# A change to a kernel

A Trainium2 kernel in raw Bass. Each change is traced through the code before it is run; then its result is given, and at the end why.

## The inputs

The reference program's inputs, by name, type and shape:

~~~text
L0_attn_resid_pre: float32 [4, 1024, 256]
L0_attn_W_Q: float32 [16, 256, 128]
L0_attn_W_K: float32 [16, 256, 128]
L0_attn_W_V: float32 [16, 256, 128]
L0_attn_W_O: float32 [16, 128, 256]
L0_attn_b_Q: float32 [16, 128]
L0_attn_b_K: float32 [16, 128]
L0_attn_b_V: float32 [16, 128]
L0_attn_b_O: float32 [256]
L0_ffn_wq_gate: int32 [704, 256]
L0_ffn_s_gate: float32 [704]
L0_ffn_wq_up: int32 [704, 256]
L0_ffn_s_up: float32 [704]
L0_ffn_wq_down: int32 [256, 704]
L0_ffn_s_down: float32 [256]
~~~

## The kernel

This version passes the check below. Parts that the changes do not touch are left out, as marked.

~~~python
from contextlib import ExitStack
import concourse.bass as bass
from concourse import mybir
ALU = mybir.AluOpType
ACT = mybir.ActivationFunctionType
AX_X = mybir.AxisListType.X
F32 = mybir.dt.float32
F32R = mybir.dt.float32r
BF16 = mybir.dt.bfloat16
I32 = mybir.dt.int32
P = 128
BATCH, SEQ, DM = 4, 1024, 256
HEADS, DH = 16, 128
HID = 704
TILES = SEQ // P
KD = DM // P
PAIRS = HEADS // 2
ITER_HEADS = 4
ITERS = HEADS // ITER_HEADS
SLOTS = ITER_HEADS * TILES
HALF = SEQ // 2
HT = -(-HID // P)
HT_AT = [min(P * t, HID - P) for t in range(HT)]
EPS_LN = 1e-5
EPS_ATTN = 1e-6
ZERO_POINT = 128.0
SCORE_SCALE = float(DH) ** -0.5
QKV_W = KD * 3 * 2 * DH
WO_W = 2 * DM
W_CHUNK = WO_W
W_CHUNKS = (QKV_W + WO_W) // W_CHUNK
GU_W = KD * 2 * HID
DN_W = HT * DM
BIAS_W = 2 * DH + 4
FIRST_SLOT = 5
CHUNKS = [-(-(i + 1) // 4) for i in range(TILES)]
CHUNKS_BEFORE = [sum(CHUNKS[:i]) for i in range(TILES)]
HEAD_CHUNKS = sum(CHUNKS)
ITER_CHUNKS = HEAD_CHUNKS * ITER_HEADS
ITER_PAIRS = SLOTS // 2
ITER_PJ = 4 * ITER_HEADS
ITER_WS = 2 * W_CHUNKS
LAST_SLOT = FIRST_SLOT + SLOTS - 1
ITER_VP = 2 * ITER_HEADS
SCORE_RING, TP_RING, RAW_RING, VRAW_RING, GU_RING, ACC_RING, Y_RING = 2, 2, 2, 1, 2, 4, 1
WS_RING, FW_RING = 2, 4
E_RING = 4
def chunks_until(tile):
    return (tile // TILES) * HEAD_CHUNKS + CHUNKS_BEFORE[tile % TILES] + CHUNKS[tile % TILES]
def tile_chunks(tile):
    blocks = tile % TILES + 1
    at = chunks_until(tile) - CHUNKS[tile % TILES]
    return [(at + c, 4 * c, min(4, blocks - 4 * c)) for c in range(CHUNKS[tile % TILES])]
def pj_at(slot, last):
    if slot < 0 or slot % TILES >= 4 or (last and slot >= SLOTS - TILES):
        return None
    head = slot // TILES + 1
    return 4 * head + slot % TILES, head, slot % TILES
def vp_at(slot, last):
    if slot < 0 or slot % TILES not in (4, 6) or (last and slot >= SLOTS // 2):
        return None
    head = slot // TILES
    pair, unit = head // 2 + 1, 2 * (head % 2) + (slot % TILES - 4) // 2
    return 4 * pair + unit, pair, unit
def build(nc, x, w_attn, biases, bo, rope_cos, rope_sin, mask, w_gu, w_dn, s_gu, s_dn, ident, out):
    with ExitStack() as ctx:
        def sb(name, shape, dt=F32):
            return ctx.enter_context(nc.sbuf_tensor(name, shape, dt))
        def ps(name, shape, dt=F32):
            return ctx.enter_context(nc.psum_tensor(name, shape, dt))
        def sem(name):
            return ctx.enter_context(nc.semaphore(name))
        xt = sb("xt", [P, 2, KD, SEQ], F32R)
        acc = sb("acc", [P, TILES, DM])
        cos_t = sb("cos_t", [P, SEQ])
        sin_t = sb("sin_t", [P, SEQ])
# ... lines 77 to 79 left out
        qk = sb("qk", [P, 2, 2, 2, SEQ], F32R)
        wt = sb("wt", [P, 2, 2, TILES, 2 * P], F32R)
        zt = sb("zt", [P, 2, 2, 2 * P], F32R)
        raw = sb("raw", [P, RAW_RING, HALF])
        swp = sb("swp", [P, RAW_RING, HALF])
        w_stage = sb("w_stage", [P, WS_RING, W_CHUNK])
        vraw = sb("vraw", [P, 2, 2 * DH])
        e_sb = sb("e_sb", [P, E_RING, SEQ])
        sg = sb("sg", [P, E_RING, SEQ], BF16)
        bias_sb = sb("bias_sb", [P, 2, BIAS_W])
        bo_sb = sb("bo_sb", [P, DM])
        sdn_sb = sb("sdn_sb", [P, DM])
        sgu_sb = sb("sgu_sb", [P, 2, HT])
        mask_sb = sb("mask_sb", [P, P], BF16)
        id_sb = sb("id_sb", [P, P])
        row_max = sb("row_max", [P, TILES])
        neg_max = sb("neg_max", [P, TILES])
        row_sum = sb("row_sum", [P, 2 * TILES])
        den = sb("den", [P, 2 * TILES])
        rinv = sb("rinv", [P, 2 * TILES])
        stats = sb("stats", [P, TILES, 6])
        mv = sb("mv", [P, TILES, 2])
        rstd = sb("rstd", [P, 2, TILES])
        xn = e_sb[:, :, :].rearrange("p a n -> p (a n)")[:, 0:TILES * DM].rearrange("p (t d) -> p t d", d=DM)
        v_flat = v_sb[:, :, :, :, :].rearrange("p a b t n -> p a (b t n)")
        qk_flat = qk[:, :, :, :, :].rearrange("p a b c n -> p a (b c n)")
        gu_hl = [x_[:, 0, 0:GU_W].rearrange("p (k m n) -> p k m n", k=KD, m=2) for x_ in (v_flat, qk_flat)]
        h_hl = [x_[:, 1, 0:HT * HALF].rearrange("p (h n) -> p h n", h=HT) for x_ in (qk_flat, v_flat)]
        dn_hl = [wt[:, 0, q, 1:1 + HT, :] for q in range(2)]
        fw_stage = [e_sb[:, 2, :], e_sb[:, 3, :], raw[:, :, :].rearrange("p a n -> p (a n)"),
                    swp[:, :, :].rearrange("p a n -> p (a n)")]
        fw = [(w_gu[:, HID * j:HID * (j + 1)], [gu_hl[q][:, j // 2, j % 2, :] for q in range(2)]) for j in range(2 * KD)]
        half_dn = DN_W // 2
        fw += [(w_dn[:, half_dn * j:half_dn * (j + 1)],
                [dn_hl[q][:, HT // 2 * j:HT // 2 * (j + 1), :].rearrange("p h n -> p (h n)") for q in range(2)])
               for j in range(2)]
        sc = ps("sc", [P, SCORE_RING, SEQ])
        tp = ps("tp", [P, TP_RING, 512])
        zp = ps("zp", [P, 512])
        mb = ps("mb", [P, 512])
# ... lines 120 to 123 left out
        ws_lo = sem("ws_lo")
# ... lines 125 to 133 left out
        xn_ready = sem("xn_ready")
        lt_ready = sem("lt_ready")
        lt_hi = sem("lt_hi")
        lt_lo = sem("lt_lo")
        pj_ready = sem("pj_ready")
        raw_ready = sem("raw_ready")
        swap_in = [sem(f"swap_in{k}") for k in range(RAW_RING)]
        parts_done = sem("parts_done")
        rot_done = sem("rot_done")
        qk_hi = sem("qk_hi")
        qk_lo = sem("qk_lo")
        vp_ready = sem("vp_ready")
        vraw_ready = sem("vraw_ready")
        v_hi = sem("v_hi")
        v_lo = sem("v_lo")
        score_ready = sem("score_ready")
        sign_ready = sem("sign_ready")
# ... lines 151 to 154 left out
        w_ready = sem("w_ready")
# ... lines 156 to 174 left out
        h_lo = sem("h_lo")
# ... lines 176 to 179 left out
        CONSTS = 7
        LN1_BANKS = (zp[:, :], mb[:, :])
        LN2_BANKS = (tp[:, 0, :], tp[:, 1, :])
        def w_target(ring, chunk, part):
            if chunk == W_CHUNKS - 1:
                return wo[:, ring, part].rearrange("p h n -> p (h n)")
            return wqkv[:, ring, part].rearrange("p k m n -> p (k m n)")[:, W_CHUNK * chunk:W_CHUNK * (chunk + 1)]
        def w_split_at(slot):
            if slot < FIRST_SLOT:
                return None
            for chunk, at in enumerate((8, 9, 15, 20)):
                if slot >= at and (slot - at) % (2 * TILES) == 0:
                    return (slot - at) // (2 * TILES), chunk
            return None
        def first_qk_bank(c):
            return sc[:, c // 2, 512 * (c % 2):512 * (c % 2 + 1)]
        def first_v_bank(unit):
            return zp if unit % 2 else mb
        def take_waits(eng):
            eng.sem_inc(passed, 1)
        block = ctx.enter_context(nc.Block())
        @block.sync
        def _(sp):
            for dst, src in ((id_sb[:, :], ident), (cos_t[:, :], rope_cos), (sin_t[:, :], rope_sin),
                             (bo_sb[:, :], bo),
                             (sdn_sb[:, :], s_dn), (sgu_sb[:, :, :], s_gu), (mask_sb[:, :], mask)):
                sp.dma_start(dst, src).then_inc(const_in, 16)
            def load_weights(n, m, chunk, ring):
                at, size = W_CHUNK * chunk, W_CHUNK
                sp.wait_ge(ws_lo, n + 1)
                src = w_attn[m:m + 1, :, at:at + size] if isinstance(m, int) else w_attn[bass.ds(m, 1), :, at:at + size]
                take_waits(sp)
                sp.dma_start(w_stage[:, ring, :], src.rearrange("a p n -> (a p) n")).then_inc(ws_in[ring], 16)
            def load_biases(m, ring):
                src = biases[m:m + 1, :, :] if isinstance(m, int) else biases[bass.ds(m, 1), :, :]
                sp.dma_start(bias_sb[:, ring, :], src.rearrange("a p n -> (a p) n")).then_inc(bias_in[ring], 16)
            for dst, s in ((xn, x_in), (acc[:, :, :], acc_in)):
                sp.dma_start(dst, x[0, :, :].rearrange("(t p) d -> p t d", p=P)).then_inc(s, 16)
            for m in range(2):
                load_biases(m, m)
                for chunk in range(W_CHUNKS):
                    load_weights(W_CHUNKS * m + chunk, m, chunk, chunk % WS_RING)
            def swap(n, c):
                sp.wait_ge(raw_ready, n + 1)
                sp.wait_ge(qk_lo, n + 1)
                r = c % RAW_RING
                for h in range(2):
                    sp.dma_start(swp[64 * h:64 * h + 64, r, :], raw[64 - 64 * h:128 - 64 * h, r, :])\
                        .then_inc(swap_in[r], 16)
            def slot(s, it, g, last):
                pj = pj_at(s - 1, last)
                if pj:
                    swap(it * ITER_PJ + pj[0], pj[2])
                ws = w_split_at(s + 2)
                if ws and not (last and s + 2 > LAST_SLOT):
                    k, chunk = ws
                    m = k if last else g * 2 + k + 2
                    if chunk == 0:
                        sp.wait_ge(raw_ready, it * ITER_PJ + 4 * (2 * k + 2))
                        take_waits(sp)
                        load_biases(m, k % 2)
                    load_weights(it * ITER_WS + W_CHUNKS * (k + 2) + chunk, m, chunk, chunk % WS_RING)
            with sp.Fori(0, BATCH) as b:
# ... lines 243 to 249 left out
                for s in range(FIRST_SLOT, LAST_SLOT + 1):
                    slot(s, b * ITERS + ITERS - 1, None, True)
                    if s == SLOTS + 1:
                        sp.wait_ge(tp_ready, b * ITERS * ITER_CHUNKS + ITERS * ITER_CHUNKS)
                        sp.wait_ge(sum_done, b * ITERS * SLOTS + ITERS * SLOTS + E_RING)
                        for n in range(FW_RING):
                            src = fw[n][0]
                            sp.dma_start(fw_stage[n][:, 0:src.shape[1]].bitcast(I32), src).then_inc(fw_in[n], 16)
                for n in range(FW_RING, len(fw)):
                    src = fw[n][0]
                    sp.wait_ge(fw_lo, b * len(fw) + n - FW_RING + 1)
                    sp.dma_start(fw_stage[n % FW_RING][:, 0:src.shape[1]].bitcast(I32), src).then_inc(fw_in[n % FW_RING], 16)
                x_next = x[bass.ds((b + 1) % BATCH, 1), :, :]
                sp.wait_ge(lt_ready, b * 8 + 8)
                sp.dma_start(xn, x_next.rearrange("a (t p) d -> p (a t) d", p=P)).then_inc(x_in, 16)
                for c in range(2):
                    sp.wait_ge(y_done, b * 4 + 2 * c + 2 + Y_RING)
                    take_waits(sp)
                    sp.dma_start(out[bass.ds(b, 1), HALF * c:HALF * (c + 1), :].rearrange("a (t p) d -> p (a t) d", p=P),
                                 acc[:, 4 * c:4 * c + 4, :]).then_inc(y_out, 16)
                sp.wait_ge(y_out, b * 32 + 32)
                take_waits(sp)
                sp.dma_start(acc[:, :, :], x_next.rearrange("a (t p) d -> p (a t) d", p=P)).then_inc(acc_in, 16)
            sp.wait_ge(y_out, 16 * 2 * BATCH)
            sp.wait_ge(x_in, 16 * (BATCH + 1))
            sp.wait_ge(acc_in, 16 * (BATCH + 1))
        @block.tensor
        def _(pe):
            def product(dst, stat, mov, start=True, stop=True, check=True):
                for n, (a, c) in enumerate(((0, 0), (0, 1), (1, 0))):
                    last = nc.tensor.matmul(dst, stat[a], mov[c], start=start and n == 0, stop=stop and n == 2,
                                            skip_group_check=not check)
                return last
            bank_user = [None]
            def wait_bank():
                if bank_user[0]:
                    pe.wait_ge(*bank_user[0])
            def project_qk(n, ring, h, c, bank=None):
                if bank is None:
                    wait_bank()
                    bank = mb[:, :]
                mat, half = 1 - c % 2, c // 2
                for k in range(KD):
                    last = product(bank, [wqkv[:, ring, q, k, mat, DH * h:DH * (h + 1)] for q in range(2)],
                                   [xt[:, q, k, HALF * half:HALF * (half + 1)] for q in range(2)], k == 0, k == KD - 1)
                last.then_inc(pj_ready, 1)
                bank_user[0] = (raw_ready, n + 1)
            def project_v(n, ring, unit, bank=None):
                if bank is None:
                    wait_bank()
                    bank = mb
                for j in range(2):
                    t = 2 * unit + j
                    for k in range(KD):
                        last = product(bank[:, 256 * j:256 * (j + 1)], [xt[:, q, k, P * t:P * (t + 1)] for q in range(2)],
                                       [wqkv[:, ring, q, k, 2, :] for q in range(2)], k == 0, k == KD - 1)
                last.then_inc(vp_ready, 1)
                bank_user[0] = (vraw_ready, n + 1)
            def scores(tile, it):
                head, i = tile // TILES, tile % TILES
                if i in (0, 4):
                    pe.wait_ge(qk_lo, it * ITER_PJ + 4 * head + i // 2 + 2 + RAW_RING)
                pe.wait_ge(negmax_ready, it * SLOTS + tile + 1)
                keys = P * (i + 1)
                for c in range(-(-keys // 512)):
                    n = max(256, min(512, keys - 512 * c))
                    last = product(sc[:, tile % 2, 512 * c:512 * c + n],
                                   [qk[:, head % 2, 1, q, P * i:P * (i + 1)] for q in range(2)],
                                   [qk[:, head % 2, 0, q, 512 * c:512 * c + n] for q in range(2)])
                last.then_inc(score_ready, 1)
            def transposes(tile, it):
                i = tile % TILES
                order = [i] + list(range(i)) if i % 2 else list(range(i + 1))
                pe.wait_ge(w_ready, it * SLOTS + tile + 1)
                for n, first, count in tile_chunks(tile):
                    pe.wait_ge(wt_lo, it * ITER_CHUNKS + n + 1)
                    for j in range(count):
                        k = order[first + j]
                        last = nc.tensor.transpose(tp[:, n % TP_RING, P * j:P * (j + 1)],
                                                   e_sb[:, tile % E_RING, P * k:P * (k + 1)], id_sb[:, :])
                    last.then_inc(tp_ready, 1)
            def weigh_values(pr, it):
                head, p = pr // 4, pr % 4
                pe.wait_ge(wt_lo, it * ITER_CHUNKS + chunks_until(2 * pr + 1) + TP_RING)
                if p == 0 and head % 2 == 0:
                    pe.wait_ge(v_lo, it * ITER_VP + 2 * head + 4 + VRAW_RING)
                pe.wait_ge(acc_done, it * ITER_PAIRS + pr + ACC_RING)
                for s in range(2 * p + 2):
                    key = 2 * p + 1 if s == 0 else s - 1
                    last = product(zp[:, 0:256], [v_sb[:, head // 2 % 2, q, key, DH * (head % 2):DH * (head % 2 + 1)] for q in range(2)],
                                   [wt[:, pr % 2, q, s, :] for q in range(2)], s == 0, s == 2 * p + 1)
                last.then_inc(z_ready, 1)
            def project_out(pr, it):
                head = pr // 4
                pe.wait_ge(z_lo, it * ITER_PAIRS + pr + 1)
                if pr % 8 == 0:
                    pe.wait_ge(ws_lo, it * ITER_WS + W_CHUNKS * (head // 2 + 1) + WS_RING)
                for j in range(2):
                    last = product(zp[:, 256 * j:256 * (j + 1)], [zt[:, pr % 2, q, P * j:P * (j + 1)] for q in range(2)],
                                   [wo[:, head // 2 % 2, q, head % 2, :] for q in range(2)])
                last.then_inc(wo_ready, 1)
            def slot(s, it, last):
                if s >= 1 and not (last and s - 1 >= SLOTS):
                    transposes(s - 1, it)
                if not (last and s + 2 >= SLOTS):
                    scores(s + 2, it)
                if s % 2 and s >= 3 and not (last and s - 3 >= SLOTS):
                    weigh_values((s - 3) // 2, it)
                if s % 2 == 0 and s >= 4 and not (last and s - 4 >= SLOTS):
                    project_out((s - 4) // 2, it)
                pj, vp = pj_at(s, last), vp_at(s, last)
                if pj:
                    n, head, c = pj
                    if c == 0 and head % 2 == 0:
                        pe.wait_ge(ws_lo, it * ITER_WS + W_CHUNKS * (head // 2 + 1) - 1 + WS_RING)
                    project_qk(it * ITER_PJ + n, head // 2 % 2, head % 2, c)
                if vp:
                    n, pair, unit = vp
                    if unit == 0:
                        pe.wait_ge(ws_lo, it * ITER_WS + W_CHUNKS * (pair + 1) - 1 + WS_RING)
                    project_v(it * ITER_VP + n, pair % 2, unit)
            def norm_transposes(ln, ns, banks):
                for n in ns:
                    half, k = n // KD, n % KD
                    if k == 0:
                        pe.wait_ge(xn_ready, ln * 2 + half + 1)
                    pe.wait_ge(lt_lo, ln * 4 + n + 1)
                    for j in range(4):
                        last = nc.tensor.transpose(banks[n % 2][:, P * j:P * (j + 1)],
                                                   xn[:, 4 * half + j, P * k:P * (k + 1)], id_sb[:, :])
                    last.then_inc(lt_ready, 1)
            def gate_up(u, b):
                c, h = u // HT, u % HT
                pe.wait_ge(h_ready, b * 2 * HT + u + 1)
                for m in range(2):
                    for k in range(KD):
                        last = product(sc[:, u % 2, 512 * m:512 * (m + 1)],
                                       [gu_hl[q][:, k, m, HT_AT[h]:HT_AT[h] + P] for q in range(2)],
                                       [xt[:, q, k, HALF * c:HALF * (c + 1)] for q in range(2)], k == 0, k == KD - 1)
                last.then_inc(gu_ready, 1)
# ... lines 390 to 404 left out
            with pe.Fori(0, BATCH) as b:
# ... lines 406 to 431 left out
                norm_transposes(b * 2 + 1, range(2 * KD), LN2_BANKS)
                pe.wait_ge(lt_lo, b * 8 + 8 + TP_RING)
                pe.wait_ge(fw_lo, b * len(fw) + 2 * KD)
                gate_up(0, b)
# ... lines 436 to 445 left out
        def _(act):
            def copy(dst, src):
                return nc.scalar.activation(dst, src, ACT.Copy)
            act.sem_inc(sum_done, E_RING)
            def weights_high(n, loads, pair_ring, chunk, ring):
                act.wait_ge(ws_in[ring], loads * 16)
                copy(w_target(pair_ring, chunk, 0), w_stage[:, ring, :]).then_inc(ws_hi, 1)
            for n in range(ITER_WS):
                weights_high(n, n // WS_RING + 1, n // W_CHUNKS, n % W_CHUNKS, n % WS_RING)
            act.wait_ge(const_in, 16 * CONSTS)
            def raw_out(n, c, head, bank=None):
                act.wait_ge(pj_ready, n + 1)
                act.wait_ge(rot_done, n + 1)
                at = 2 * DH + 2 * (head % 2) + c % 2
                nc.scalar.activation(raw[:, c % 2, :], mb[:, :] if bank is None else bank, ACT.Identity,
                                     bias=bias_sb[:, head // 2 % 2, at:at + 1]).then_inc(raw_ready, 1)
            def qk_high(n, c, ring):
                act.wait_ge(rot_done, n + 1 + RAW_RING)
                copy(qk[:, ring, c % 2, 0, HALF * (c // 2):HALF * (c // 2 + 1)], swp[:, c % 2, :]).then_inc(qk_hi, 1)
            def v_high(n, ring, unit):
                act.wait_ge(vraw_ready, n + 1)
                copy(v_sb[:, ring, 0, 2 * unit:2 * unit + 2, :], vraw[:, :, :]).then_inc(v_hi, 1)
            def signs(tile, it):
                keys = P * (tile % TILES + 1)
                act.wait_ge(sum_done, it * SLOTS + tile + 1)
                act.wait_ge(score_ready, it * SLOTS + tile + 1)
                nc.scalar.activation(sg[:, tile % E_RING, 0:keys], sc[:, tile % 2, 0:keys], ACT.Sign).then_inc(sign_ready, 1)
            def exps(tile, it):
                keys = P * (tile % TILES + 1)
                act.wait_ge(negmax_ready, it * SLOTS + tile + 1 + SCORE_RING)
                e = e_sb[:, tile % E_RING, 0:keys]
                nc.scalar.activation(e, e, ACT.Exp, bias=neg_max[:, tile % TILES:tile % TILES + 1]).then_inc(exp_ready, 1)
            def sums(tile, it):
                keys = P * (tile % TILES + 1)
                act.wait_ge(w_ready, it * SLOTS + tile + 1)
                nc.scalar.activation(sg[:, tile % E_RING, 0:keys], e_sb[:, tile % E_RING, 0:keys], ACT.Abs,
                                     accum_out=row_sum[:, tile % 16:tile % 16 + 1]).then_inc(sum_done, 1)
            def z_high(pr, it):
                act.wait_ge(z_ready, it * ITER_PAIRS + pr + 1)
                copy(zt[:, pr % 2, 0, :], zp[:, 0:256]).then_inc(z_hi, 1)
            def wt_high(tile, it):
                i = tile % TILES
                for n, first, count in tile_chunks(tile):
                    at = first + 1 - i % 2
                    act.wait_ge(tp_ready, it * ITER_CHUNKS + n + 1)
                    copy(wt[:, tile // 2 % 2, 0, at:at + count, P * (i % 2):P * (i % 2 + 1)],
                         tp[:, n % TP_RING, 0:P * count].rearrange("p (j n) -> p j n", n=P)).then_inc(wt_hi, 1)
            def slot(s, it, last):
                if s % 2 == 0 and s >= 4 and not (last and s - 4 >= SLOTS):
                    z_high((s - 4) // 2, it)
                pj = pj_at(s - 1, last)
                if pj:
                    n, head, c = pj
                    if c == 0 and head % 2 == 0:
                        act.wait_ge(bias_in[head // 2 % 2], it * 16 + 16 * (head // 4 + 1))
                    raw_out(it * ITER_PJ + n, c, head)
                if not (last and s >= SLOTS):
                    exps(s, it)
                if s >= 1 and not (last and s - 1 >= SLOTS):
                    wt_high(s - 1, it)
                    sums(s - 1, it)
                pj, vp = pj_at(s - 3, last), vp_at(s - 2, last)
                if pj:
                    n, head, c = pj
                    qk_high(it * ITER_PJ + n, c, head % 2)
                if not (last and s + 2 >= SLOTS):
                    signs(s + 2, it)
                if vp:
                    n, pair, unit = vp
                    v_high(it * ITER_VP + n, pair % 2, unit)
                ws = w_split_at(s)
                if ws:
                    k, chunk = ws
                    if chunk == W_CHUNKS - 1:
                        act.wait_ge(wo_ready, it * ITER_PAIRS + 8 * (k + 1))
                    n = W_CHUNKS * (k + 2) + chunk
                    weights_high(it * ITER_WS + n, it * (ITER_WS // WS_RING) + n // WS_RING + 1, k % 2, chunk, n % WS_RING)
            def ffn_weights_high(n, b):
                act.wait_ge(fw_in[n % FW_RING], b * (16 * len(range(n % FW_RING, len(fw), FW_RING))) + 16 * (n // FW_RING + 1))
                src, dst = fw[n]
                nc.scalar.activation(dst[0], fw_stage[n % FW_RING][:, 0:src.shape[1]].bitcast(I32), ACT.Copy,
                                     bias=-ZERO_POINT).then_inc(fw_hi, 1)
            def norm_root(ln):
                act.wait_ge(ln_var, ln + 1)
                nc.scalar.activation(rstd[:, 1, :], rstd[:, 0, :], ACT.Sqrt).then_inc(ln_std, 1)
            def norm_high(ln, ns, banks):
                for n in ns:
                    half, k = n // KD, n % KD
                    act.wait_ge(lt_ready, ln * 4 + n + 1)
                    copy(xt[:, 0, k, HALF * half:HALF * (half + 1)], banks[n % 2]).then_inc(lt_hi, 1)
            norm_root(0)
            norm_high(0, range(2 * KD), LN1_BANKS)
            with act.Fori(0, BATCH) as b:
# ... lines 539 to 560 left out
                def silu(u):
                    act.wait_ge(gu_ready, b * 2 * HT + u + 1)
                    act.wait_ge(h_ready, b * 2 * HT + u + 1)
                    nc.scalar.activation(raw[:, u % 2, :], sc[:, u % 2, 0:512], ACT.Silu,
                                         scale=sgu_sb[:, 0, u % HT:u % HT + 1]).then_inc(silu_ready, 1)
                silu(0)
                for u in range(2 * HT):
# ... lines 568 to 571 left out
                    if u == HT + 3:
                        norm_root(b * 2 + 2)
                    act.wait_ge(h_ready, b * 2 * HT + u + 1 + GU_RING)
                    copy(h_hl[0][:, u % HT, :], swp[:, u % 2, :]).then_inc(h_hi, 1)
                norm_high(b * 2 + 2, range(2, 4), LN1_BANKS)
        @block.vector
        def _(dve):
            def low(dst, whole, high):
                return nc.vector.tensor_tensor(dst, whole, high.bitcast(F32), ALU.subtract)
            for s, depth in ((negmax_ready, SCORE_RING), (wt_lo, TP_RING), (qk_lo, RAW_RING),
# ... lines 582 to 584 left out
            def norm_stats(ln, src):
                for t in range(TILES):
                    nc.vector.bn_stats(stats[:, t, :], src[:, t, :]).then_inc(ln_stat, 1)
                dve.wait_ge(ln_stat, ln * TILES + TILES)
                take_waits(dve)
                for t in range(TILES):
                    nc.vector.bn_aggr(mv[:, t, :], stats[:, t, :]).then_inc(ln_aggr, 1)
                dve.wait_ge(ln_aggr, ln * TILES + TILES)
                nc.vector.tensor_scalar(rstd[:, 0, :], mv[:, :, 1], EPS_LN, None, ALU.add).then_inc(ln_var, 1)
            def norm_scale(ln, src):
                dve.wait_ge(ln_std, ln + 1)
                nc.vector.reciprocal(rstd[:, 0, :], rstd[:, 1, :]).then_inc(ln_rstd, 1)
                dve.wait_ge(ln_rstd, ln + 1)
                for t in range(TILES):
                    last = nc.vector.tensor_scalar(xn[:, t, :], src[:, t, :], mv[:, t, 0:1], rstd[:, 0, t:t + 1],
                                                   ALU.subtract, ALU.mult)
                    if t % 4 == 3:
                        last.then_inc(xn_ready, 1)
            def norm_low(ln, banks):
                for n in range(2 * KD):
                    half, k = n // KD, n % KD
                    dve.wait_ge(lt_hi, ln * 4 + n + 1)
                    at = slice(HALF * half, HALF * (half + 1))
                    low(xt[:, 1, k, at], banks[n % 2], xt[:, 0, k, at]).then_inc(lt_lo, 1)
            def rotate_parts(swaps, c):
                dve.wait_ge(swap_in[c % 2], 32 * swaps)
                half = c // 2
                nc.vector.tensor_tensor(raw[:, c % 2, :], raw[:, c % 2, :], cos_t[:, HALF * half:HALF * (half + 1)], ALU.mult)
                nc.vector.tensor_tensor(swp[:, c % 2, :], swp[:, c % 2, :], sin_t[:, HALF * half:HALF * (half + 1)],
                                        ALU.mult).then_inc(parts_done, 1)
            def qk_low(n, c, ring):
                dve.wait_ge(qk_hi, n + 1)
                at = slice(HALF * (c // 2), HALF * (c // 2 + 1))
                low(qk[:, ring, c % 2, 1, at], swp[:, c % 2, :], qk[:, ring, c % 2, 0, at]).then_inc(qk_lo, 1)
            def v_bias(n, ring, bank=None):
                dve.wait_ge(vp_ready, n + 1)
                dve.wait_ge(v_lo, n + 1)
                for j in range(2):
                    last = nc.vector.tensor_tensor(vraw[:, j, :], (mb if bank is None else bank)[:, 256 * j:256 * (j + 1)], bias_sb[:, ring, 0:2 * DH], ALU.add)
                last.then_inc(vraw_ready, 1)
            def maxima(tile, it):
                i = tile % TILES
                n, keys, ring = it * SLOTS + tile, P * (i + 1), tile % E_RING
                dve.wait_ge(sign_masked, n + 1)
                take_waits(dve)
                nc.vector.tensor_tensor_reduce(e_sb[:, ring, 0:keys], sc[:, tile % 2, 0:keys], sg[:, ring, 0:keys],
                                               SCORE_SCALE, 0.0, ALU.mult, ALU.max, row_max[:, i:i + 1]).then_inc(abs_ready, 1)
            def negate(tile, it):
                i = tile % TILES
                dve.wait_ge(abs_ready, it * SLOTS + tile + 1)
                nc.vector.tensor_scalar(neg_max[:, i:i + 1], row_max[:, i:i + 1], -1.0, None, ALU.mult).then_inc(negmax_ready, 1)
            def denominators(pr, it):
                at = 2 * pr % 16
                dve.wait_ge(sum_done, it * SLOTS + 2 * pr + 2 + E_RING)
                nc.vector.tensor_scalar(den[:, at:at + 2], row_sum[:, at:at + 2], EPS_ATTN, None, ALU.add).then_inc(den_ready, 1)
            def reciprocals(pr, it):
                at = 2 * pr % 16
                dve.wait_ge(den_ready, it * ITER_PAIRS + pr + 1)
                nc.vector.reciprocal(rinv[:, at:at + 2], den[:, at:at + 2]).then_inc(rinv_ready, 1)
            def accumulate(pr, it):
                n, at = it * ITER_PAIRS + pr, 2 * pr % 16
                dve.wait_ge(rinv_ready, n + 1)
                dve.wait_ge(wo_ready, n + 1)
                dve.wait_ge(acc_done, n + 1)
                for j in range(2):
                    row = acc[:, 2 * (pr % 4) + j, :]
                    last = nc.vector.scalar_tensor_tensor(row, zp[:, 256 * j:256 * (j + 1)], rinv[:, at + j:at + j + 1], row,
                                                          ALU.mult, ALU.add)
                last.then_inc(acc_done, 1)
            def z_low(pr, it):
                dve.wait_ge(z_hi, it * ITER_PAIRS + pr + 1)
                low(zt[:, pr % 2, 1, :], zp[:, 0:256], zt[:, pr % 2, 0, :]).then_inc(z_lo, 1)
            def wt_low(tile, it):
                i = tile % TILES
                for n, first, count in tile_chunks(tile):
                    at = first + 1 - i % 2
                    dve.wait_ge(wt_hi, it * ITER_CHUNKS + n + 1)
                    hi, lo = [wt[:, tile // 2 % 2, q, at:at + count, P * (i % 2):P * (i % 2 + 1)] for q in range(2)]
                    low(lo, tp[:, n % TP_RING, 0:P * count].rearrange("p (j n) -> p j n", n=P), hi).then_inc(wt_lo, 1)
            def slot(s, it, last):
                projected_out = s % 2 == 0 and s >= 4 and not (last and s - 4 >= SLOTS)
                if projected_out:
                    z_low((s - 4) // 2, it)
                if s % 2 and s >= 5 and not (last and s - 5 >= SLOTS):
                    accumulate((s - 5) // 2, it)
                if not (last and s + 1 >= SLOTS):
                    maxima(s + 1, it)
                if projected_out:
                    denominators((s - 4) // 2, it)
                vp = vp_at(s - 1, last)
                if vp:
                    n, pair, unit = vp
                    if unit == 0:
                        dve.wait_ge(bias_in[pair % 2], it * 16 + 16 * (pair // 2 + 1))
                    v_bias(it * ITER_VP + n, pair % 2)
                if not (last and s + 1 >= SLOTS):
                    negate(s + 1, it)
                if projected_out:
                    reciprocals((s - 4) // 2, it)
                pj = pj_at(s - 2, last)
                if pj:
                    n, head, c = pj
                    rotate_parts(it * (ITER_PJ // 2) + n // 2 + 1, c)
                if s >= 1 and not (last and s - 1 >= SLOTS):
                    wt_low(s - 1, it)
                pj = pj_at(s - 3, last)
                if pj:
                    n, head, c = pj
                    qk_low(it * ITER_PJ + n, c, head % 2)
            def ffn_weights_low(n, b):
                dve.wait_ge(fw_hi, b * len(fw) + n + 1)
                src, dst = fw[n]
                nc.vector.scalar_tensor_tensor(dst[1], fw_stage[n % FW_RING][:, 0:src.shape[1]].bitcast(I32), ZERO_POINT,
                                               dst[0].bitcast(F32), ALU.subtract, ALU.subtract).then_inc(fw_lo, 1)
            dve.wait_ge(x_in, 16)
            norm_stats(0, xn)
            norm_scale(0, xn)
            norm_low(0, LN1_BANKS)
            with dve.Fori(0, BATCH) as b:
                dve.wait_ge(bias_in[0], b * 64 + 16)
                dve.wait_ge(y_done, b * 4 + Y_RING)
                v_bias(b * 32, 0, first_v_bank(0))
                for c in range(4):
                    rotate_parts(b * 32 + c // 2 + 1, c)
                    if c < 3:
                        v_bias(b * 32 + c + 1, 0, first_v_bank(c + 1))
                    qk_low(b * 64 + c, c, 0)
                maxima(0, b * ITERS)
                negate(0, b * ITERS)
                dve.wait_ge(acc_in, b * 16 + 16)
# ... lines 715 to 723 left out
                for s in range(FIRST_SLOT, LAST_SLOT + 1):
                    slot(s, b * ITERS + ITERS - 1, True)
                dve.wait_ge(acc_done, b * 64 + 64 + ACC_RING)
                for n in range(FW_RING):
                    ffn_weights_low(n, b)
# ... lines 729 to 733 left out
                def hidden(u):
                    dve.wait_ge(silu_ready, b * 2 * HT + u + 1)
                    dve.wait_ge(h_lo, b * 2 * HT + u + 1)
                    nc.vector.scalar_tensor_tensor(swp[:, u % 2, :], sc[:, u % 2, 512:1024], sgu_sb[:, 1, u % HT:u % HT + 1],
                                                   raw[:, u % 2, :], ALU.mult, ALU.mult).then_inc(h_ready, 1)
                def output(c):
                    dve.wait_ge(dn_ready, b * 2 + c + 1)
                    for j in range(2):
                        n = b * 4 + 2 * c + j
                        dve.wait_ge(y_done, n + 1)
                        for k in range(2):
                            last = nc.vector.tensor_tensor(vraw[:, k, :], tp[:, j, 256 * k:256 * (k + 1)], sdn_sb[:, :], ALU.mult)
                        last.then_inc(y_scaled, 1)
                        dve.wait_ge(y_scaled, n + 1)
                        rows = acc[:, 4 * c + 2 * j:4 * c + 2 * j + 2, :]
                        nc.vector.tensor_tensor(rows, rows, vraw[:, :, :], ALU.add).then_inc(y_done, 1)
                for u in range(HT + 2):
                    hidden(u)
# ... lines 752 to 757 left out
                        norm_scale(b * 2 + 2, xn)
                    hidden(u)
                norm_low(b * 2 + 2, LN1_BANKS)
                output(1)
        @block.gpsimd
        def _(pool):
            for s, depth in ((rot_done, RAW_RING), (v_lo, VRAW_RING), (h_lo, GU_RING), (ws_lo, WS_RING)):
                pool.sem_inc(s, depth)
            for r in range(2):
                for q in range(2):
                    nc.gpsimd.memset(wt[:, r, q, 0, 0:P].bitcast(F32), 0.0).then_inc(zero_done, 1)
            def weights_low(n, pair_ring, chunk, ring):
                pool.wait_ge(ws_hi, n + 1)
                nc.gpsimd.tensor_tensor(w_target(pair_ring, chunk, 1), w_stage[:, ring, :],
                                        w_target(pair_ring, chunk, 0).bitcast(F32), ALU.subtract).then_inc(ws_lo, 1)
            for n in range(ITER_WS):
                weights_low(n, n // W_CHUNKS, n % W_CHUNKS, n % WS_RING)
            pool.wait_ge(const_in, 16 * CONSTS)
            def mask_signs(tile, it):
                i = tile % TILES
                diag = sg[:, tile % E_RING, P * i:P * (i + 1)]
                pool.wait_ge(sign_ready, it * SLOTS + tile + 1)
                nc.gpsimd.tensor_tensor(diag, diag, mask_sb[:, :], ALU.mult).then_inc(sign_masked, 1)
            def rotate_add(n, c):
                pool.wait_ge(parts_done, n + 1)
                nc.gpsimd.tensor_tensor(swp[:, c % 2, :], swp[:, c % 2, :], raw[:, c % 2, :], ALU.add).then_inc(rot_done, 1)
            def v_low(n, ring, unit):
                pool.wait_ge(v_hi, n + 1)
                at = slice(2 * unit, 2 * unit + 2)
                nc.gpsimd.tensor_tensor(v_sb[:, ring, 1, at, :], vraw[:, :, :], v_sb[:, ring, 0, at, :].bitcast(F32),
                                        ALU.subtract).then_inc(v_lo, 1)
            def weights(tile, it):
                keys = P * (tile % TILES + 1)
                pool.wait_ge(exp_ready, it * SLOTS + tile + 1)
                e = e_sb[:, tile % E_RING, 0:keys]
                nc.gpsimd.tensor_tensor(e, e, sg[:, tile % E_RING, 0:keys], ALU.mult).then_inc(w_ready, 1)
            def slot(s, it, last):
                if not (last and s >= SLOTS):
                    weights(s, it)
                pj = pj_at(s - 2, last)
                if pj:
                    n, head, c = pj
                    rotate_add(it * ITER_PJ + n, c)
                vp = vp_at(s - 2, last)
                if vp:
                    n, pair, unit = vp
                    v_low(it * ITER_VP + n, pair % 2, unit)
                ws = w_split_at(s)
                if ws:
                    k, chunk = ws
                    n = W_CHUNKS * (k + 2) + chunk
                    weights_low(it * ITER_WS + n, k % 2, chunk, n % WS_RING)
                if not (last and s + 2 >= SLOTS):
                    mask_signs(s + 2, it)
            with pool.Fori(0, BATCH) as b:
# ... lines 813 to 824 left out
                for u in range(2 * HT):
                    pool.wait_ge(h_hi, b * 2 * HT + u + 1)
                    nc.gpsimd.tensor_tensor(h_hl[1][:, u % HT, :], swp[:, u % 2, :], h_hl[0][:, u % HT, :].bitcast(F32),
                                            ALU.subtract).then_inc(h_lo, 1)
def kernel(L0_attn_resid_pre, L0_attn_W_Q, L0_attn_W_K, L0_attn_W_V, L0_attn_W_O, L0_attn_b_Q, L0_attn_b_K, L0_attn_b_V,
           L0_attn_b_O, L0_ffn_wq_gate, L0_ffn_s_gate, L0_ffn_wq_up, L0_ffn_s_up, L0_ffn_wq_down, L0_ffn_s_down):
# ... lines 831 to 835 left out
    def by_pair(w, order):
        w = np.asarray(w)[:, :, order].reshape(PAIRS, 2, KD, P, DH)
        return w.transpose(0, 3, 2, 1, 4).reshape(PAIRS, P, KD, 2 * DH)
# ... lines 839 to 864 left out
    aps = [nc.dram_tensor(n, a.shape, mybir.dt.from_np(a.dtype), kind="ExternalInput").ap() for n, a in arrays.items()]
    out = nc.dram_tensor("out", (BATCH, SEQ, DM), F32, kind="ExternalOutput").ap()
# ... lines 867 to 869 left out
~~~

## The check

Each version is built for the chip and then run in the instruction-level simulator with its race detector on. The run must end, and the outputs must be finite and agree with the reference within bounds. A version can fail by a data race, a semaphore race, a deadlock, NaN or inf, wrong values, a read of memory that it has not written, or a refusal by the build. The simulator fills memory that was never written with NaN and refuses most reads of bytes that still belong to an earlier tile. The race detector takes semaphore waits and drains, with what follows from them, as order. Queue order serves between TensorE's matmuls and transposes, except in the row-tile case below; on another engine it does not order a compute instruction's write after an earlier compute instruction's read, whatever the distance. It also counts as data races, when nothing orders them, two engines on one PSUM bank and 32-partition quadrant, reads included; two matmuls from different row tiles of one tiling mode into one bank and quadrant; and two Pool instructions in which different Q7 cores both read or both write the same 16 partitions, the cores being counted from each operand's start partition. A wait on an engine's compute instruction covers its earlier compute instructions. Most reads of SBUF or PSUM bytes last written under another tensor's name are refused, padding included.

## Change 1, to the kernel above

~~~diff
--- before.py
+++ after.py
@@ -42,9 +42,10 @@
 ITER_WS = 2 * W_CHUNKS
 LAST_SLOT = FIRST_SLOT + SLOTS - 1
 ITER_VP = 2 * ITER_HEADS
-SCORE_RING, TP_RING, RAW_RING, VRAW_RING, GU_RING, ACC_RING, Y_RING = 2, 2, 2, 1, 2, 4, 1
+SCORE_RING, TP_RING, RAW_RING, VRAW_RING, GU_RING, ACC_RING, Y_RING = 2, 2, 3, 1, 2, 4, 1
 WS_RING, FW_RING = 2, 4
 E_RING = 4
+E_AT = [sum(P * (TILES - E_RING + 1 + r) for r in range(i)) for i in range(E_RING + 1)]
 def chunks_until(tile):
     return (tile // TILES) * HEAD_CHUNKS + CHUNKS_BEFORE[tile % TILES] + CHUNKS[tile % TILES]
 def tile_chunks(tile):
@@ -84,8 +85,8 @@
         swp = sb("swp", [P, RAW_RING, HALF])
         w_stage = sb("w_stage", [P, WS_RING, W_CHUNK])
         vraw = sb("vraw", [P, 2, 2 * DH])
-        e_sb = sb("e_sb", [P, E_RING, SEQ])
-        sg = sb("sg", [P, E_RING, SEQ], BF16)
+        e_sb = sb("e_sb", [P, E_AT[-1]])
+        sg = sb("sg", [P, E_AT[-1]], BF16)
         bias_sb = sb("bias_sb", [P, 2, BIAS_W])
         bo_sb = sb("bo_sb", [P, DM])
         sdn_sb = sb("sdn_sb", [P, DM])
@@ -100,14 +101,14 @@
         stats = sb("stats", [P, TILES, 6])
         mv = sb("mv", [P, TILES, 2])
         rstd = sb("rstd", [P, 2, TILES])
-        xn = e_sb[:, :, :].rearrange("p a n -> p (a n)")[:, 0:TILES * DM].rearrange("p (t d) -> p t d", d=DM)
+        xn = e_sb[:, 0:TILES * DM].rearrange("p (t d) -> p t d", d=DM)
         v_flat = v_sb[:, :, :, :, :].rearrange("p a b t n -> p a (b t n)")
         qk_flat = qk[:, :, :, :, :].rearrange("p a b c n -> p a (b c n)")
         gu_hl = [x_[:, 0, 0:GU_W].rearrange("p (k m n) -> p k m n", k=KD, m=2) for x_ in (v_flat, qk_flat)]
         h_hl = [x_[:, 1, 0:HT * HALF].rearrange("p (h n) -> p h n", h=HT) for x_ in (qk_flat, v_flat)]
         dn_hl = [wt[:, 0, q, 1:1 + HT, :] for q in range(2)]
-        fw_stage = [e_sb[:, 2, :], e_sb[:, 3, :], raw[:, :, :].rearrange("p a n -> p (a n)"),
-                    swp[:, :, :].rearrange("p a n -> p (a n)")]
+        raw_flat, swp_flat = [x_[:, :, :].rearrange("p a n -> p (a n)") for x_ in (raw, swp)]
+        fw_stage = [e_sb[:, TILES * DM:], swp_flat, raw_flat[:, 0:HID], raw_flat[:, HID:2 * HID]]
         fw = [(w_gu[:, HID * j:HID * (j + 1)], [gu_hl[q][:, j // 2, j % 2, :] for q in range(2)]) for j in range(2 * KD)]
         half_dn = DN_W // 2
         fw += [(w_dn[:, half_dn * j:half_dn * (j + 1)],
@@ -137,7 +138,7 @@
         lt_lo = sem("lt_lo")
         pj_ready = sem("pj_ready")
         raw_ready = sem("raw_ready")
-        swap_in = [sem(f"swap_in{k}") for k in range(RAW_RING)]
+        swap_in = [sem(f"swap_in{k}") for k in range(4)]
         parts_done = sem("parts_done")
         rot_done = sem("rot_done")
         qk_hi = sem("qk_hi")
@@ -191,6 +192,12 @@
                 if slot >= at and (slot - at) % (2 * TILES) == 0:
                     return (slot - at) // (2 * TILES), chunk
             return None
+        def e_tile(tile):
+            at = E_AT[tile % E_RING]
+            return e_sb[:, at:at + P * (tile % TILES + 1)]
+        def sg_tile(tile):
+            at = E_AT[tile % E_RING]
+            return sg[:, at:at + P * (tile % TILES + 1)]
         def first_qk_bank(c):
             return sc[:, c // 2, 512 * (c % 2):512 * (c % 2 + 1)]
         def first_v_bank(unit):
@@ -221,11 +228,10 @@
                     load_weights(W_CHUNKS * m + chunk, m, chunk, chunk % WS_RING)
             def swap(n, c):
                 sp.wait_ge(raw_ready, n + 1)
-                sp.wait_ge(qk_lo, n + 1)
                 r = c % RAW_RING
                 for h in range(2):
                     sp.dma_start(swp[64 * h:64 * h + 64, r, :], raw[64 - 64 * h:128 - 64 * h, r, :])\
-                        .then_inc(swap_in[r], 16)
+                        .then_inc(swap_in[c], 16)
             def slot(s, it, g, last):
                 pj = pj_at(s - 1, last)
                 if pj:
@@ -326,7 +332,7 @@
                     for j in range(count):
                         k = order[first + j]
                         last = nc.tensor.transpose(tp[:, n % TP_RING, P * j:P * (j + 1)],
-                                                   e_sb[:, tile % E_RING, P * k:P * (k + 1)], id_sb[:, :])
+                                                   e_tile(tile)[:, P * k:P * (k + 1)], id_sb[:, :])
                     last.then_inc(tp_ready, 1)
             def weigh_values(pr, it):
                 head, p = pr // 4, pr % 4
@@ -455,13 +461,13 @@
             act.wait_ge(const_in, 16 * CONSTS)
             def raw_out(n, c, head, bank=None):
                 act.wait_ge(pj_ready, n + 1)
-                act.wait_ge(rot_done, n + 1)
+                act.wait_ge(qk_lo, n + 1 if c == RAW_RING else n - c + RAW_RING)
                 at = 2 * DH + 2 * (head % 2) + c % 2
-                nc.scalar.activation(raw[:, c % 2, :], mb[:, :] if bank is None else bank, ACT.Identity,
+                nc.scalar.activation(raw[:, c % RAW_RING, :], mb[:, :] if bank is None else bank, ACT.Identity,
                                      bias=bias_sb[:, head // 2 % 2, at:at + 1]).then_inc(raw_ready, 1)
             def qk_high(n, c, ring):
-                act.wait_ge(rot_done, n + 1 + RAW_RING)
-                copy(qk[:, ring, c % 2, 0, HALF * (c // 2):HALF * (c // 2 + 1)], swp[:, c % 2, :]).then_inc(qk_hi, 1)
+                act.wait_ge(rot_done, n + 1)
+                copy(qk[:, ring, c % 2, 0, HALF * (c // 2):HALF * (c // 2 + 1)], swp[:, c % RAW_RING, :]).then_inc(qk_hi, 1)
             def v_high(n, ring, unit):
                 act.wait_ge(vraw_ready, n + 1)
                 copy(v_sb[:, ring, 0, 2 * unit:2 * unit + 2, :], vraw[:, :, :]).then_inc(v_hi, 1)
@@ -469,16 +475,16 @@
                 keys = P * (tile % TILES + 1)
                 act.wait_ge(sum_done, it * SLOTS + tile + 1)
                 act.wait_ge(score_ready, it * SLOTS + tile + 1)
-                nc.scalar.activation(sg[:, tile % E_RING, 0:keys], sc[:, tile % 2, 0:keys], ACT.Sign).then_inc(sign_ready, 1)
+                nc.scalar.activation(sg_tile(tile), sc[:, tile % 2, 0:keys], ACT.Sign).then_inc(sign_ready, 1)
             def exps(tile, it):
                 keys = P * (tile % TILES + 1)
                 act.wait_ge(negmax_ready, it * SLOTS + tile + 1 + SCORE_RING)
-                e = e_sb[:, tile % E_RING, 0:keys]
+                e = e_tile(tile)
                 nc.scalar.activation(e, e, ACT.Exp, bias=neg_max[:, tile % TILES:tile % TILES + 1]).then_inc(exp_ready, 1)
             def sums(tile, it):
                 keys = P * (tile % TILES + 1)
                 act.wait_ge(w_ready, it * SLOTS + tile + 1)
-                nc.scalar.activation(sg[:, tile % E_RING, 0:keys], e_sb[:, tile % E_RING, 0:keys], ACT.Abs,
+                nc.scalar.activation(sg_tile(tile), e_tile(tile), ACT.Abs,
                                      accum_out=row_sum[:, tile % 16:tile % 16 + 1]).then_inc(sum_done, 1)
             def z_high(pr, it):
                 act.wait_ge(z_ready, it * ITER_PAIRS + pr + 1)
@@ -606,16 +612,16 @@
                     dve.wait_ge(lt_hi, ln * 4 + n + 1)
                     at = slice(HALF * half, HALF * (half + 1))
                     low(xt[:, 1, k, at], banks[n % 2], xt[:, 0, k, at]).then_inc(lt_lo, 1)
-            def rotate_parts(swaps, c):
-                dve.wait_ge(swap_in[c % 2], 32 * swaps)
+            def rotate_parts(heads, c):
+                dve.wait_ge(swap_in[c], heads * 32)
                 half = c // 2
-                nc.vector.tensor_tensor(raw[:, c % 2, :], raw[:, c % 2, :], cos_t[:, HALF * half:HALF * (half + 1)], ALU.mult)
-                nc.vector.tensor_tensor(swp[:, c % 2, :], swp[:, c % 2, :], sin_t[:, HALF * half:HALF * (half + 1)],
+                nc.vector.tensor_tensor(raw[:, c % RAW_RING, :], raw[:, c % RAW_RING, :], cos_t[:, HALF * half:HALF * (half + 1)], ALU.mult)
+                nc.vector.tensor_tensor(swp[:, c % RAW_RING, :], swp[:, c % RAW_RING, :], sin_t[:, HALF * half:HALF * (half + 1)],
                                         ALU.mult).then_inc(parts_done, 1)
             def qk_low(n, c, ring):
                 dve.wait_ge(qk_hi, n + 1)
                 at = slice(HALF * (c // 2), HALF * (c // 2 + 1))
-                low(qk[:, ring, c % 2, 1, at], swp[:, c % 2, :], qk[:, ring, c % 2, 0, at]).then_inc(qk_lo, 1)
+                low(qk[:, ring, c % 2, 1, at], swp[:, c % RAW_RING, :], qk[:, ring, c % 2, 0, at]).then_inc(qk_lo, 1)
             def v_bias(n, ring, bank=None):
                 dve.wait_ge(vp_ready, n + 1)
                 dve.wait_ge(v_lo, n + 1)
@@ -627,7 +633,7 @@
                 n, keys, ring = it * SLOTS + tile, P * (i + 1), tile % E_RING
                 dve.wait_ge(sign_masked, n + 1)
                 take_waits(dve)
-                nc.vector.tensor_tensor_reduce(e_sb[:, ring, 0:keys], sc[:, tile % 2, 0:keys], sg[:, ring, 0:keys],
+                nc.vector.tensor_tensor_reduce(e_tile(tile), sc[:, tile % 2, 0:keys], sg_tile(tile),
                                                SCORE_SCALE, 0.0, ALU.mult, ALU.max, row_max[:, i:i + 1]).then_inc(abs_ready, 1)
             def negate(tile, it):
                 i = tile % TILES
@@ -665,6 +671,10 @@
                 projected_out = s % 2 == 0 and s >= 4 and not (last and s - 4 >= SLOTS)
                 if projected_out:
                     z_low((s - 4) // 2, it)
+                pj = pj_at(s - 4, last)
+                if pj:
+                    n, head, c = pj
+                    qk_low(it * ITER_PJ + n, c, head % 2)
                 if s % 2 and s >= 5 and not (last and s - 5 >= SLOTS):
                     accumulate((s - 5) // 2, it)
                 if not (last and s + 1 >= SLOTS):
@@ -681,16 +691,12 @@
                     negate(s + 1, it)
                 if projected_out:
                     reciprocals((s - 4) // 2, it)
+                if s >= 1 and not (last and s - 1 >= SLOTS):
+                    wt_low(s - 1, it)
                 pj = pj_at(s - 2, last)
                 if pj:
                     n, head, c = pj
-                    rotate_parts(it * (ITER_PJ // 2) + n // 2 + 1, c)
-                if s >= 1 and not (last and s - 1 >= SLOTS):
-                    wt_low(s - 1, it)
-                pj = pj_at(s - 3, last)
-                if pj:
-                    n, head, c = pj
-                    qk_low(it * ITER_PJ + n, c, head % 2)
+                    rotate_parts(it * ITER_HEADS + head + 1, c)
             def ffn_weights_low(n, b):
                 dve.wait_ge(fw_hi, b * len(fw) + n + 1)
                 src, dst = fw[n]
@@ -705,7 +711,7 @@
                 dve.wait_ge(y_done, b * 4 + Y_RING)
                 v_bias(b * 32, 0, first_v_bank(0))
                 for c in range(4):
-                    rotate_parts(b * 32 + c // 2 + 1, c)
+                    rotate_parts(b * HEADS + 1, c)
                     if c < 3:
                         v_bias(b * 32 + c + 1, 0, first_v_bank(c + 1))
                     qk_low(b * 64 + c, c, 0)
@@ -761,7 +767,7 @@
                 output(1)
         @block.gpsimd
         def _(pool):
-            for s, depth in ((rot_done, RAW_RING), (v_lo, VRAW_RING), (h_lo, GU_RING), (ws_lo, WS_RING)):
+            for s, depth in ((v_lo, VRAW_RING), (h_lo, GU_RING), (ws_lo, WS_RING)):
                 pool.sem_inc(s, depth)
             for r in range(2):
                 for q in range(2):
@@ -775,12 +781,12 @@
             pool.wait_ge(const_in, 16 * CONSTS)
             def mask_signs(tile, it):
                 i = tile % TILES
-                diag = sg[:, tile % E_RING, P * i:P * (i + 1)]
+                diag = sg_tile(tile)[:, P * i:P * (i + 1)]
                 pool.wait_ge(sign_ready, it * SLOTS + tile + 1)
                 nc.gpsimd.tensor_tensor(diag, diag, mask_sb[:, :], ALU.mult).then_inc(sign_masked, 1)
             def rotate_add(n, c):
                 pool.wait_ge(parts_done, n + 1)
-                nc.gpsimd.tensor_tensor(swp[:, c % 2, :], swp[:, c % 2, :], raw[:, c % 2, :], ALU.add).then_inc(rot_done, 1)
+                nc.gpsimd.tensor_tensor(swp[:, c % RAW_RING, :], swp[:, c % RAW_RING, :], raw[:, c % RAW_RING, :], ALU.add).then_inc(rot_done, 1)
             def v_low(n, ring, unit):
                 pool.wait_ge(v_hi, n + 1)
                 at = slice(2 * unit, 2 * unit + 2)
@@ -789,15 +795,15 @@
             def weights(tile, it):
                 keys = P * (tile % TILES + 1)
                 pool.wait_ge(exp_ready, it * SLOTS + tile + 1)
-                e = e_sb[:, tile % E_RING, 0:keys]
-                nc.gpsimd.tensor_tensor(e, e, sg[:, tile % E_RING, 0:keys], ALU.mult).then_inc(w_ready, 1)
+                e = e_tile(tile)
+                nc.gpsimd.tensor_tensor(e, e, sg_tile(tile), ALU.mult).then_inc(w_ready, 1)
             def slot(s, it, last):
-                if not (last and s >= SLOTS):
-                    weights(s, it)
-                pj = pj_at(s - 2, last)
+                pj = pj_at(s - 3, last)
                 if pj:
                     n, head, c = pj
                     rotate_add(it * ITER_PJ + n, c)
+                if not (last and s >= SLOTS):
+                    weights(s, it)
                 vp = vp_at(s - 2, last)
                 if vp:
                     n, pair, unit = vp
~~~

### Trace

1. Hunks in order.
- Constants: RAW_RING 2 to 3; new E_AT.
- `e_sb`, `sg`: flat [P, E_AT[-1]].
- `xn` and `fw_stage`: new slices of e_sb, swp and raw.
- `swap_in`: four semaphores.
- `e_tile`, `sg_tile`: new views.
- SP `swap`: loses its qk_lo wait and increments swap_in[c].
- PE transposes read e_tile.
- ACT `raw_out` waits on qk_lo instead of rot_done; `qk_high` waits rot_done n+1; signs, exps and sums use the views.
- DVE `rotate_parts` counts heads; `qk_low` moves from pj_at(s-3) at slot end to pj_at(s-4) near slot start; `rotate_parts` goes after `wt_low`.
- Pool: rot_done loses its preset; `rotate_add` moves to pj_at(s-3), ahead of weights.

2. Shapes. E_AT adds 128*(5+r): [0, 640, 1408, 2304, 3328]. Ring r holds local tiles r and r+4; the larger needs 128*(r+5), so tile 4 needs 640, tile 5 768, tile 6 896, tile 7 1024. Each fits exactly. The first transpose of tile 7 reads columns 896:1024 of its view. Mask diagonals 128*i:128*(i+1) lie inside.

3. Space. raw and swp gain 2048 bytes each; e_sb drops from 16384 to 13312 and sg from 8192 to 6656. Net change is -512 bytes per partition.

4. fw_stage widths. Stage 0 is 2048:3328, 1280 wide; stage 1 is swp, 1536; stages 2 and 3 are raw 0:704 and 704:1408. Loads 0 to 3 are 704 wide, and loads 4 and 5 are 1536/2 = 768 wide, into stages 0 and 1. All fit.

5. Does `xn` now collide with a score tile? xn is 0:2048, so it reaches ring 2 (1408:2304), formerly outside it. For LN2, DVE writes xn after `dve.wait_ge(acc_done, b * 64 + 64 + ACC_RING)`. The last accumulate follows sum_done for tile 31 (ACT reads, themselves after Pool's w_ready) and wo_ready from PE, after all transposes. For the next batch, maxima(2) writes 1408:1792 after sign_masked, back through sign_ready to score_ready on PE, later than the LN1 transposes that read xn. Both directions are ordered. The x_next DMA waits lt_ready b*8+8, the end of the LN2 transposes.

6. First loads at SP slot 33. They wait for all tp_ready and all sum_done. In the last iteration `pj_at` returns None from slot 24, so the last projection is slot 19 and its qk_low is in DVE slot 23. Transposes of tile 31 wait on wt_lo increments from much later DVE slots, and those follow qk_low 23. raw, swp and rings 2 and 3 are free.

7. raw/swp ring reuse. Buffers for c = 0,1,2,3 are 0,1,2,0. qk_lo starts at RAW_RING = 3 through `(qk_lo, RAW_RING)`. For c=3, the wait is n+1, hence n-2 lows, meaning c=0 of this head is finished. At n=3 that is qk_lo 4, one low. For c=0..2 the wait is n-c+3: all lows of the earlier heads. At n=4 that is 7 = 3+4. This covers buffer 0 (last used by c=3), 1 and 2.

8. Does the removed swap wait open swp? swap waits raw_ready n+1, whose ACT instruction had waited on qk_lo. That low followed qk_hi, which followed rot_done and Pool's read of raw. So the DMA into swp comes after the DVE, ACT and Pool readers. DVE's own in-place writes for c=3 also follow swap_in[3], hence the low of c=0.

9. Is swap_in[c] counted right? Each head adds two DMAs, 32 in all, to each c. Prologue head: b*16+1. Slot loop, it=0, head 1: 2*32 = 64. At slot 34 of it=0, pj_at(32) gives head 5: 6*32, the same as it=1, head 1. Last iteration it=3, head 3: 16*32; next batch 17*32. The next head's swap cannot start until all lows of the previous head are in, after DVE passed its wait. Only full totals are awaited, so no partial increment satisfies a wait.

10. rot_done offsets. The preset 2 and the old wait n+1+2 are replaced by 0 and n+1. Printed users are raw_out (changed) and qk_high (changed). Act and pool regions that are partly left out are not guessed at.

11. Can raw_out c=3 deadlock the slots? Take projection slots 8k..8k+3. ACT slot 8k+4 waits for the low of c=0, in DVE slot 8k+4 right after z_low. z_low needs z_high, earlier in that ACT slot. The low needs qk_high of c=0 in ACT slot 8k+3, which needs Pool's rotate_add at the head of Pool slot 8k+3, which needs rotate_parts in DVE slot 8k+2. DVE slot 8k+3 needs swap of c=1 (raw_out in ACT slot 8k+2) and wt_high in ACT slot 8k+3. Nothing points forward to the stalled ACT instruction.

12. Does the new Pool head block? At slot s, rotate_add needs DVE slot s-1 to end. That slot needs sign_masked for tile s, from Pool slot s-2, and wt_high(s-2), based on weights(s-2). Weights(s) is not needed. No cycle.

13. Do scores get q and k in time? Head h tile 0 is scored in slot 8h-2 and needs two lows, now in slots 8h-4 and 8h-3. Tile 4, in slot 8h+2, needs four lows; the last is in 8h-1. The waits contain RAW_RING and follow the preset.

14. Batch prologue. DVE runs rotate_parts(0), v_bias(1), qk_low(0), rotate_parts(1). The old raw_out(3) required rotate_add(1), which already came after qk_low(0) in DVE order, so the left-out ACT order must place qk_high(0) before raw_out(3). The new wait for qk_low(0) therefore adds no cycle. The waits of raw_out 0 to 2 ask only for the previous batch's 64 lows.

15. Stage 1 in FFN. Load 5 lands in swp 0:768 after fw_lo b*6+2, which frees load 1's bytes. hidden(0) then writes swp 0:512: is low(5)'s DVE read ordered before it? Queue order does not serve. hidden(0) waits silu_ready, back to gate_up(0), which follows `pe.wait_ge(lt_lo, b * 8 + 8 + TP_RING)`. That wait covers DVE instructions ahead of the final norm_low increment. The placement of low(5) is in left-out DVE lines; if ahead of norm_low, it is covered. The printed fw_lo wait, 4, alone would not cover it. No printed line shows a failure.

16. Stages 2 and 3 in raw: silu(0) writes raw 0:512 after gu_ready, itself after fw_lo b*6+4, which covers loads 2 and 3 including ACT's reads. Stage 0 lies outside xn, so load 4 does not meet LN2.

17. Weighing. No certain fault appears. The riskiest new access is load 5 in swp against hidden(0), closed by the lt_lo wait provided the left-out DVE lines put the weights first. The ring itself is closed by `act.wait_ge(qk_lo, n + 1 if c == RAW_RING else n - c + RAW_RING)`. The forecast is a pass, with a data race as the leading alternative.

Verdict before the run: it passes the check (chance of passing: 80 in 100).

### Result

The version passed the check.

## Why change 1 passed

A near version deadlocked:

~~~text
DeadlockException: Deadlock detected!
simulate(): machine quiescent with 32 timeline(s) still parked — deadlock:
  core 0 I-136: parked on SemWait { wait: SyncWait { sync_type: semaphore, id: 121, ant_name: Some("raw_ready"), wait_mode: sem_ge_reg, wait_value: None, wait_reg: Some("SP_tmp_133") }, receive_overhead_ns: 0 }
  core 0 I-3680: parked on SemWait { wait: SyncWait { sync_type: semaphore, id: 129, ant_name: Some("qk_lo"), wait_mode: sem_ge_reg, wait_value: None, wait_reg: Some("Activation_tmp_3676") }, receive_overhead_ns: 8 }
[cut]
~~~

From that version to this one:

~~~diff
--- before.py
+++ after.py
@@ -672,4 +672,8 @@
                 if projected_out:
                     z_low((s - 4) // 2, it)
+                pj = pj_at(s - 4, last)
+                if pj:
+                    n, head, c = pj
+                    qk_low(it * ITER_PJ + n, c, head % 2)
                 if s % 2 and s >= 5 and not (last and s - 5 >= SLOTS):
                     accumulate((s - 5) // 2, it)
@@ -690,8 +694,4 @@
                 if s >= 1 and not (last and s - 1 >= SLOTS):
                     wt_low(s - 1, it)
-                pj = pj_at(s - 4, last)
-                if pj:
-                    n, head, c = pj
-                    qk_low(it * ITER_PJ + n, c, head % 2)
                 pj = pj_at(s - 2, last)
                 if pj:
~~~

The tightest place is the reuse of buffer 0 by c=3 in the ring of three. In ACT slot 8k+4, `raw_out` for c=3 runs ahead of `exps` and `wt_high` and waits `act.wait_ge(qk_lo, n + 1 if c == RAW_RING else n - c + RAW_RING)`: with the preset of 3, it needs the low of c=0. That low comes from `pj = pj_at(s - 4, last)` in DVE slot 8k+4. Here it stands straight after `z_low`, whose `z_high` precedes `raw_out` on ACT. Its `qk_high` ran in ACT slot 8k+3, after Pool's `rotate_add` in Pool slot 8k+3, so nothing it needs lies behind the parked instruction.

In the near version the same block follows `wt_low(s - 1, it)`, which waits `wt_hi`. The increment comes from `wt_high(s - 1, it)`, behind `raw_out` in the same ACT slot. ACT waits for `qk_lo`, DVE for `wt_hi`: a cycle. The message shows ACT's I-3680 parked on `qk_lo` and SP's I-136 on `raw_ready`, the swap starved by the missing `raw_out`. The DVE line is cut, so its park on `wt_hi` is likely, not shown.

The deciding rule is in the code: each engine takes its own stream in order, and the producer stood behind a wait for work queued behind its consumer.

The trace in hindsight. The forecast was right. Step 11 decided it: it places the low "right after z_low" and finds its sources in ACT, Pool and DVE slots that do not need the stalled `raw_out`. It does not spell out that a place after `wt_low` would close a cycle.



Step 17 names load 5 in `swp` as the riskiest access; the near run points to the place of `qk_low` instead. Steps 14 and 15 rest on left-out lines: ACT's prologue order, and where `ffn_weights_low` for load 5 stands. The pass settles both doubts for the simulator, as well as step 12's question about the Pool head. It settles nothing about the chip.

To carry over. When a ring's reuse wait moves to a later stage's semaphore, find the instruction that supplies the increment and check that nothing ahead of it on its engine waits for work queued behind the new wait; here, `qk_low` had to precede `wt_low` in the slot.
